# A change to a kernel

A Trainium2 kernel in raw Bass. Each change is traced through the code before it is run; then its result is given, and at the end why.

## The inputs

From the reference program:

~~~python
kernel_name = 'mk_gnn_resnorm_d4_gnn_r16_048ff0'
~~~

The reference program's inputs, by name, type and shape:

~~~text
x: float32 [6250, 256]
src: int32 [106250]
dst: int32 [106250]
edge_weight: float32 [106250]
edge_weight1: float32 [106250, 1]
L0_gnn_weight: float32 [32, 256]
L0_gnn_gamma: float32 [256]
L0_gnn_beta: float32 [256]
L1_gnn_Wq: float32 [256, 256]
L1_gnn_bq: float32 [256]
L1_gnn_Wk: float32 [256, 256]
L1_gnn_bk: float32 [256]
L1_gnn_Wv: float32 [256, 256]
L1_gnn_bv: float32 [256]
L1_gnn_Wo: float32 [256, 256]
L1_gnn_bo: float32 [256]
L2_gnn_W1: float32 [256, 256]
L2_gnn_a1_src: float32 [4, 64]
L2_gnn_a1_dst: float32 [4, 64]
L2_gnn_b1: float32 [256]
L2_gnn_ln_g: float32 [256]
L2_gnn_ln_b: float32 [256]
L2_gnn_W2: float32 [256, 256]
L2_gnn_a2_src: float32 [1, 256]
L2_gnn_a2_dst: float32 [1, 256]
L2_gnn_b2: float32 [256]
L3_gnn_W: float32 [256, 256]
L3_gnn_b: float32 [256]
L3_gnn_gamma: float32 [256]
L3_gnn_beta: float32 [256]
~~~

## The kernel

This version passes the check below. Parts that the changes do not touch are left out, as marked.

~~~python
import concourse.bass as bass
from concourse import mybir
# ... lines 3 to 8 stand in the diff
N, E, D = 6250, 106250, 256
G = 16
T = 832
NB = T // G
FULL, REST = divmod(E, 128)
# ... lines 14 to 20 stand in the diff
MKW = 513
LOOPS2 = 1250
# ... lines 23 to 26 left out
            [1, 1, 1, -1, -1, 1, -1, -1], [1, -1, 1, 1, -1, -1, 1, -1]]
WIDTH = [256, 512, 260, 257, 256]
# ... lines 29 to 34 stand in the diff
    if isinstance(value, int) and value <= 0:
        return
    eng.wait_ge(sem, value)
def gate(eng, sem, value):
    wait(eng, sem, value)
    eng.nop(nofuse=True)
def gnn_kernel(nc, a, out):
    ctx = ExitStack()
    with ctx:
        def sb(name, shape, dt=F32):
            return ctx.enter_context(nc.sbuf_tensor(name, shape, dt))
        def sem(name):
            return ctx.enter_context(nc.semaphore(name))
# ... lines 48 to 54 left out
        q_t = dram("q_t", (NP, D))
# ... lines 56 to 62 left out
        mk1 = dram("mk1", (T, MKW))
        mk4 = dram("mk4", (NB, 4, G, MKW))
# ... lines 65 to 79 stand in the diff
        stage = sb("stage", [128, 4, G], I32)
        mk = sb("mk", [128, 2, MKW])
        sc = sb("sc", [128, 2, 128])
        fw = sb("fw", [128, 128])
        mx = sb("mx", [128, 128])
        m2 = sb("m2", [128, 128])
        dd = sb("dd", [128, 128])
        px = sb("px", [128, 128])
        w8 = sb("w8", [128, 2, G, 8])
        edw = sb("edw", [128, 2, G, 4])
        corr = sb("corr", [128, 2, 4])
# ... lines 91 to 96 stand in the diff
        selc4 = sb("selc4", [128, 384])
        seld8 = sb("seld8", [128, 256])
        seld4 = sb("seld4", [128, 256])
        degm = sb("degm", [1, 128])
# ... lines 101 to 106 left out
        banks = [ctx.enter_context(nc.psum_tensor(f"bank{k}", [128, 512], F32)) for k in range(8)]
        ag, ot, qe, m0, m1 = banks[0:2], banks[2:4], banks[4:6], banks[6], banks[7]
        selc = {H1: selc8, H2: selc4}
        seld = {H1: seld8, H2: seld4}
        at = [0]
        def view(*shape, dt=F32):
            size = 1
            for s in shape:
# ... lines 115 to 121 stand in the diff
                v = v.rearrange("p (u v) -> p u v", u=shape[0])
            if len(shape) == 3:
# ... lines 124 to 135 left out
        at[0] = 0
# ... lines 137 to 145 left out
        at[0] = shared
# ... lines 147 to 153 left out
        as_b = view(256)
        ad_b = view(256)
# ... lines 156 to 162 stand in the diff
        s_rowsdma = sem("lasts_loaded")
        s_prep = sem("prep_rows")
        s_prep_t = sem("prep_transposed")
# ... lines 166 to 174 stand in the diff
                    "mk0", "mk1", "qe", "prod", "red", "qw0", "qw1", "qw2", "qw3")})
            if L == 2:
                p.update({k: sem(f"{k}{L}") for k in ("qeg", "z", "ed0", "ed1")})
# ... lines 178 to 181 left out
        for P in range(5):
# ... lines 183 to 189 left out
            NODE.append({k: sem(f"n_{k}{P}") for k in names})
        s_deg = sem("deg_moved")
        s_sq = sem("to_square_root")
        s_sqd = sem("square_root_taken")
        block = ctx.enter_context(nc.Block())
        nbar = {}
        def barrier(eng):
            k = nbar.get(id(eng), 0) + 1
            nbar[id(eng)] = k
            eng.drain()
# ... lines 200 to 212 stand in the diff
            with eng.Fori(3, NT // 2 - 2) as i:
                body(i, 0)
                body(i, 1)
# ... lines 216 to 224 left out
        def _(sp):
# ... lines 226 to 255 left out
            sp.dma_start(mk1[C6:T, :], mkr[0:T - C6, 6, :]).then_inc(s_mkst, 16)
# ... lines 257 to 261 left out
            sp.wait_ge(s_mkst, 16 * (2 + H1 + H2))
            sp.wait_ge(s_x0, 48)
            barrier(sp)
            mk_of = {1: mk8, 2: mk4, 3: mk1}
            for L in range(5):
# ... lines 267 to 275 stand in the diff
                            .then_inc(p[f"mk{par}"], 16)
                        for k in range(G):
# ... lines 278 to 291 stand in the diff
                bc = lambda v, w: v.rearrange("(o w) -> o w", o=1).to_broadcast([128, w])
                def load(dst_v, src_v):
# ... lines 294 to 338 left out
                def moves(i, off):
                    ok, n, par, use = tile_of(i, off, 0)
                    if ok and resid is not None:
                        wait(sp, q["var"], n - 1)
                        sp.nop(nofuse=True)
                        sp.dma_start(xr[:, par, :], resid[ds(n * 128, 128), :]).then_inc(q[f"xr{par}"], 16)
                    ok, n, par, use = tile_of(i, off, 2)
                    if ok and L != 2:
                        wait(sp, q["xn"], n + 1)
                        sp.nop(nofuse=True)
                        if keep is not None:
                            sp.dma_start(keep[ds(n * 128, 128), :], xn[:, par, :]).then_inc(q[f"st{par}"], 16)
                            if L == 3:
                                sp.dma_start(xs_t[ds(n * 128, 128), :], xs[:, par, :]).then_inc(q[f"ps{par}"], 16)
                        elif not isinstance(n, int) or 128 * (n + 1) <= N:
                            sp.dma_start(out[ds(n * 128, 128), :], xn[:, par, :]).then_inc(q[f"st{par}"], 16)
                        elif 128 * n < N:
                            sp.dma_start(out[128 * n:N, :], xn[0:N - 128 * n, par, :]).then_inc(q[f"st{par}"], 16)
                        else:
                            sp.nop().then_inc(q[f"st{par}"], 16)
                    ok, n, par, use = tile_of(i, off, 4)
                    if ok and L < 3:
                        wait(sp, q["po"], n + 1)
                        sp.nop(nofuse=True)
                        rws = ds(n * 128, 128)
                        if L == 0:
                            sp.dma_start(kv_t[rws, :], po[:, par, 0:512]).then_inc(q[f"ps{par}"], 16)
                            sp.dma_start(q_t[rws, :], po[:, par, 512:768]).then_inc(q[f"ps{par}"], 16)
# ... lines 367 to 380 left out
        def _(pool):
# ... lines 382 to 389 left out
            pool.sem_inc(s_const, 1)
# ... lines 391 to 411 left out
            ones_where(selc4[:, 0:256].rearrange("p (g f) -> p g f", g=4), [[-G, 4], [0, 64]])
            ones_where(selc4[:, 256:384], [[-G, 128]])
# ... lines 414 to 419 stand in the diff
            barrier(pool)
            for L in range(5):
                p, W = PASS[L], WIDTH[L]
                nc.gpsimd.tensor_copy(stage[:, 0, :], src_c[:, 0:G]).then_inc(p["staged"], 1)
                with pool.Fori(0, NB // 4) as i:
                    for s in range(4):
                        nc.gpsimd.tensor_copy(stage[:, (s + 1) % 4, :], src_c[:, ds(i * (4 * G) + (s + 1) * G, G)])\
                            .then_inc(p["staged"], 1)
# ... lines 428 to 439 stand in the diff
                barrier(pool)
                q = NODE[L]
                if L < 3:
                    def clear(i, off):
                        ok, n, par, use = tile_of(i, off, 1)
                        if ok:
                            wait(pool, q["pre"], n + 1)
# ... lines 447 to 453 left out
        def _(act):
            barrier(act)
            for L in range(5):
                p, H = PASS[L], HEADS[L]
                R = G * H
                if H:
# ... lines 460 to 476 stand in the diff
                        wait(act, p["pb"], b + (past(L) + 1))
# ... lines 478 to 484 stand in the diff
                    act.sem_inc(q["ch"], 2)
                if L < 4:
                    act.sem_inc(q["xtc"], 2)
                if L in (0, 1, 4):
                    for m in range({0: 3, 1: 1, 4: 1}[L]):
                        act.wait_ge(q["wt"], m + 1)
# ... lines 491 to 522 left out
                def stages(i, off):
                    ok, n, par, use = tile_of(i, off, 3)
                    if ok and L == 3:
                        wait(act, q["xt"], n + 1)
# ... lines 527 to 529 left out
                    if ok and L < 3:
                        wait(act, q["xt"], n + 1)
                        wait(act, q["pj"], n + 1)
                        act.activation(xt[:, par, :], (m0, m1)[par][:, 0:256], ACT.Copy)\
                            .then_inc(q["xtc"], 1)
                    ok, n, par, use = tile_of(i, off, 0)
                    if ok and L in (0, 4):
                        wait(act, q["y"], n + 1)
# ... lines 538 to 546 left out
                    ok, n, par, use = tile_of(i, off, 4)
                    if ok and L < 3:
                        wait(act, q["pj"], n + 3)
                        wait(act, q[f"ps{par}"], use * 32)
# ... lines 551 to 555 left out
                    ok, n, par, use = tile_of(i, off, 1)
# ... lines 557 to 562 left out
        def _(pe):
            mm = nc.tensor.matmul
            tr = nc.tensor.transpose
            pe.wait_ge(s_const, 2)
            for c in range(21):
# ... lines 568 to 574 left out
                tr(ot[c % 2][:, 0:n], rows_v[0:n, c7, :], ident[0:n, 0:n]).then_inc(s_prep_t, 1)
            barrier(pe)
# ... lines 577 to 649 stand in the diff
                                mm(m1[0:1, 128:128 + R], mx[0:R, 127:128], ident[0:R, 0:R], start=True, stop=True)\
                                    .then_inc(p["row"], 1)
                            if scores and k == 9:
                                gate(pe, p["ch2"], b + (past(L) + 1))
                                mm(m1[0:R, 256:257], rows[0:1, 5, 0:R], ones[0:1, 0:1], start=True, stop=True)
                                mm(m1[0:R, 257:258], rows[0:1, 4, 0:R], ones[0:1, 0:1], start=True, stop=True)\
                                    .then_inc(p["col"], 1)
# ... lines 657 to 675 stand in the diff
                    pe.wait_ge(q["wl"], 16 * {0: 16, 1: 5, 4: 5}[L])
                    for m in range({0: 3, 1: 1, 4: 1}[L]):
# ... lines 678 to 683 left out
                        ins.then_inc(q["wt"], 1)
# ... lines 685 to 699 left out
                pe.sem_inc(q["y"], 2)
                if L < 3:
                    pe.sem_inc(q["pj"], 2)
                def stages(i, off):
                    ok, n, par, use = tile_of(i, off, 0)
                    if ok and L in (1, 2):
                        if isinstance(n, int) and n == 0:
                            pe.wait_ge(q["clr"], 1)
                        wait(pe, q["pre"], n - 1)
# ... lines 709 to 713 left out
                    ok, n, par, use = tile_of(i, off, 3)
# ... lines 715 to 721 left out
                    ok, n, par, use = tile_of(i, off, 1)
                    if ok:
                        pe.wait_ge(q["pre"], n + 1)
                        wait(pe, q["var"], n - 1)
# ... lines 726 to 734 left out
                    ok, n, par, use = tile_of(i, off, 3)
                    if ok and L < 3:
                        pe.wait_ge(q["xtc"], n + 3)
                        wait(pe, q["po"], n - 1)
# ... lines 739 to 756 left out
        def _(dve):
# ... lines 758 to 777 left out
            dve.sem_inc(s_prep, 3)
            for c in range(21):
# ... lines 780 to 783 left out
                v.tensor_copy(dst_v[:, 128 * c7:128 * c7 + n], ot[c % 2][:, 0:n]).then_inc(s_prep_c, 1)
# ... lines 785 to 794 left out
            v.tensor_scalar(cneg_r[:, :], cneg_r[:, :], -BIG, None, ALU.mult)
            v.tensor_scalar(sneg_r[:, :], sneg_r[:, :], -BIG, None, ALU.mult)
            barrier(dve)
# ... lines 798 to 835 stand in the diff
                    if L == 1:
                        dve.sem_inc(p["prod"], 2)
                        dve.sem_inc(p["red"], 2)
                    if L == 2:
# ... lines 840 to 855 stand in the diff
                                ins = v.tensor_reduce(
                                    sv[:, 2 * r:2 * r + 2, :],
                                    prod[:, r % 2, :, :].rearrange("p t (h d) -> p t h d", h=H), AX.X, ALU.add)
                                ins.then_inc(p["red"], 1)
                            for r in range(8):
                                if r % 2 == 0:
                                    ready(2 * r)
# ... lines 863 to 869 stand in the diff
                            reduce(7)
# ... lines 871 to 889 stand in the diff
                        dve.drain()
# ... lines 891 to 897 stand in the diff
                        tail = m1[0:1, 128:128 + R].rearrange("p (h t) -> p h t", h=H)
                        fp = fprev[0:1, 0:H].unsqueeze(2)
                        v.tensor_copy(hv(0)[:, :, 1:G], nb(sneg_r, 1, G - 1))
                        tt(hv(6)[:, :, 0:1], fp, nb(sneg_r, 0, 1), ALU.add)
                        dve.wait_ge(p["row"], b + (past(L) + 1))
                        v.tensor_copy(hv(1), tail)
                        tt(hv(2)[:, :, 0:G - 1], head[:, :, 1:G], nb(cneg_r, 1, G - 1), ALU.add)
                        tt(hv(5)[:, :, 0:1], fp, nb(cneg_r, 0, 1), ALU.add)
                        dve.drain()
                        tt(hv(1)[:, :, 0:1], hv(1)[:, :, 0:1], hv(6)[:, :, 0:1], ALU.max)
                        v.tensor_tensor_scan(out=rows[0:1, 3, 0:R][:, ::-1], data0=rows[0:1, 0, 1:R + 1][:, ::-1],
                                             data1=rows[0:1, 2, 0:R][:, ::-1], initial=-BIG,
                                             op0=ALU.add, op1=ALU.max)
                        dve.drain()
                        v.tensor_tensor_scan(out=rows[0:1, 4, 0:R], data0=rows[0:1, 0, 0:R],
                                             data1=rows[0:1, 1, 0:R], initial=-BIG, op0=ALU.add, op1=ALU.max)
                        dve.drain()
                        tt(rows[0:1, 4, 0:R], rows[0:1, 4, 0:R], rows[0:1, 3, 0:R], ALU.max)
                        dve.drain()
                        tt(hv(5)[:, :, 1:G], hv(4)[:, :, 0:G - 1], nb(cneg_r, 1, G - 1), ALU.add)
# ... lines 918 to 924 stand in the diff
                        v.scalar_tensor_tensor(m2[0:R, :], mk[0:R, par, 129:257], cl[0:R, 0:1], mx[0:R, :],
                                               ALU.add, ALU.max)
                        dve.drain()
                        v.scalar_tensor_tensor(m2[0:R, :], mk[0:R, par, 257:385], cl[0:R, 1:2], m2[0:R, :],
                                               ALU.add, ALU.max)
                        dve.drain()
                        tt(dd[0:R, :], m0[0:R, 0:128], m2[0:R, :], ALU.subtract)
                        tt(cl[0:R, 2:3], cl[0:R, 0:1], m2[0:R, 0:1], ALU.subtract)
                        dve.drain()
                        if L > 1:
# ... lines 935 to 973 stand in the diff
                    dve.wait_ge(q["wl"], 16 * 16)
# ... lines 975 to 982 left out
                    dve.sem_inc(q["w"], 1)
                if L in (1, 2):
# ... lines 985 to 993 left out
                    dve.sem_inc(q["w"], 1)
                if L == 3:
# ... lines 996 to 1005 left out
                    dve.sem_inc(q["w"], 1)
                if L in (0, 4):
                    if L == 4:
                        dve.wait_ge(q["wl"], 16 * 5)
                    def measure(c, par):
# ... lines 1011 to 1015 left out
                        if L == 4:
# ... lines 1017 to 1019 left out
                            dve.sem_inc(q["ch"], 1)
# ... lines 1021 to 1037 left out
                    v.tensor_scalar(bn[:, :, 1], bn[:, :, 1], EPS, None, ALU.add).then_inc(s_sq, 1)
# ... lines 1039 to 1050 left out
                    dve.sem_inc(q["w"], 1)
                if L in (1, 2, 3):
# ... lines 1053 to 1057 left out
                    dve.sem_inc(q["clr"], 1)
                def stages(i, off):
                    ok, n, par, use = tile_of(i, off, 0)
                    if ok and L in (1, 2, 3):
# ... lines 1062 to 1067 left out
                        tt(pre[:, par, :].rearrange("p (k j) -> p k j", k=2), acc[:, 0:2, ds(n * 128, 128)], dn,
                           ALU.mult).then_inc(q["pre"], 1)
                    ok, n, par, use = tile_of(i, off, 1)
                    if ok:
                        dve.wait_ge(q["y"], n + 3)
                        wait(dve, q["xn"], n - 1)
# ... lines 1074 to 1076 left out
                        if L != 2:
                            dve.wait_ge(q[f"xr{par}"], use * 16 + 16)
# ... lines 1079 to 1088 left out
                    ok, n, par, use = tile_of(i, off, 2)
                    if ok:
                        dve.wait_ge(q["std"], n + 1)
                        v.reciprocal(lnst[:, par, 10:11], lnst[:, par, 9:10])
                        if L != 2:
                            wait(dve, q[f"st{par}"], use * 16)
                        if L < 4:
                            wait(dve, q["xt"], n - 1)
# ... lines 1097 to 1107 left out
                        if L == 3:
                            dve.drain()
                            wait(dve, q[f"ps{par}"], use * 16)
# ... lines 1111 to 1135 left out
~~~

## The check

Each version is built for the chip and then run in the instruction-level simulator with its race detector on. The run must end, and the outputs must be finite and agree with the reference within bounds. A version can fail by a data race, a semaphore race, a deadlock, NaN or inf, wrong values, a read of memory that it has not written, or a refusal by the build. The simulator fills memory that was never written with NaN and refuses most reads of bytes that still belong to an earlier tile.

## Change 1, to the kernel above

~~~diff
--- before.py
+++ after.py
@@ -3,6 +3,7 @@
 from contextlib import ExitStack
 F32 = mybir.dt.float32
 I32 = mybir.dt.int32
+BF16 = mybir.dt.bfloat16
 ALU = mybir.AluOpType
 ACT = mybir.ActivationFunctionType
 AX = mybir.AxisListType
@@ -14,7 +15,8 @@
 NT = 50
 NP = NT * 128
 CH, NCH = 250, 25
-RING_USES = 64 * (NB // 2)
+SETS = [4, 2, 4, 4, 4]
+SLOT = [260, 512, 260, 260, 260]
 BIG = 1.0e30
 EPS = 1e-5
 H1, H2 = 8, 4
@@ -29,6 +31,10 @@
 HEADS = [0, H1, H2, 1, 0]
 PLANES = [2, 3, 3, 3, 2]
 ds = bass.ds
+def ring_base(L, k):
+    return sum(64 * (NB // SETS[m]) for m in range(L) if k < 4 * SETS[m])
+def groups_before(L):
+    return sum(4 * NB + (HEADS[m] == 0) for m in range(L))
 def past(L):
     return NB * (L - 1)
 def wait(eng, sem, value):
@@ -65,15 +71,18 @@
         mk8 = dram("mk8", (NB, 8, G, MKW))
         table = [a["x"], kv_t, g1_t, g2_t, xs_t]
         acc = sb("acc", [128, 3, NP])
-        ring = sb("ring", [128, 32, 512])
-        rflat = ring[:, :, :].rearrange("p s w -> p (s w)")
-        oh = sb("oh", [128, 2, G, 128])
-        oht = sb("oht", [128, 2, 4, 128])
-        qw = sb("qw", [128, 4, 256])
+        ring = sb("ring", [128, 64 * 260])
+        rflat = ring[:, :]
+        rings = [ring[:, 0:4 * SETS[L] * 4 * SLOT[L]].rearrange("p (s w) -> p s w", w=SLOT[L]) for L in range(5)]
+        ohc = sb("ohc", [128, 2, 4, 128])
+        ohb = sb("ohb", [128, 2, 4, 128], BF16)
+        oht = sb("oht", [128, 4, 4, 128])
+        qw = sb("qw", [128, 8, 256])
         prod = sb("prod", [128, 2, 2, 256])
         src_c = sb("src_c", [128, T + G], I32)
         rel_c = sb("rel_c", [128, T + G])
         ew_c = sb("ew_c", [128, T + G])
+        rel_s = sb("rel_s", [128, 4, G])
         base_r = sb("base_r", [1, T], I32)
         cneg_r = sb("cneg_r", [1, T])
         sneg_r = sb("sneg_r", [1, T])
@@ -91,6 +100,8 @@
         cl = sb("cl", [128, 4])
         ident = sb("ident", [128, 128])
         iota = sb("iota", [128, 128])
+        ident_b = sb("ident_b", [128, 128], BF16)
+        iota_b = sb("iota_b", [128, 128], BF16)
         ones = sb("ones", [128, 128])
         zeros = sb("zeros", [128, 128])
         selc8 = sb("selc8", [128, 384])
@@ -115,7 +126,7 @@
                 size *= s
             v = rflat[:, at[0]:at[0] + size]
             at[0] += size
-            assert at[0] <= 32 * 512
+            assert at[0] <= 64 * 260
             if dt is not F32:
                 v = v.bitcast(dt)
             if len(shape) == 2:
@@ -156,7 +167,7 @@
         wtmp = view(256)
         xs = view(2, 256)
         bar = sem("bar")
-        s_ring = [sem(f"ring_ready{k}") for k in range(8)]
+        s_ring = [sem(f"ring_ready{k}") for k in range(16)]
         s_const = sem("const_ready")
         s_prep_dma = sem("prep_loaded")
         s_base = sem("base_loaded")
@@ -166,9 +177,10 @@
         s_prep_c = sem("prep_copied")
         s_mkst = sem("masks_stored")
         s_x0 = sem("x0_stored")
+        shared_sems = {k: sem(k) for k in ("staged", "added", "wready")}
         PASS = []
         for L in range(5):
-            p = {k: sem(f"{k}{L}") for k in ("staged", "agg", "added", "wready")}
+            p = {"agg": sem(f"agg{L}"), **shared_sems}
             if L == 1:
                 p.update({k: sem(f"{k}{L}") for k in (
                     "oh", "oht", "ohtc", "s", "st", "ch1", "row", "ch2", "col", "ch3", "px", "pb", "w",
@@ -200,13 +212,19 @@
             eng.sem_inc(bar, 1)
             eng.wait_ge(bar, 5 * k)
             eng.nop(nofuse=True)
-        def softmax_batches(eng, body):
+        def softmax_batches(eng, L, body):
+            U = SETS[L]
+            loops = (NB - 2) // U
             body(0, 0, True, False)
-            with eng.Fori(0, (NB - 2) // 2) as i:
-                body(i * 2 + 1, 1, True, True)
-                body(i * 2 + 2, 0, True, True)
-            body(NB - 1, 1, True, True)
-            body(NB, 0, False, True)
+            with eng.Fori(0, loops) as i:
+                for o in range(1, U + 1):
+                    body(i, o, True, True)
+            for b in range(loops * U + 1, NB):
+                body(0, b, True, True)
+            body(0, NB, False, True)
+        def batch_at(L, i, o):
+            U = SETS[L]
+            return i * U + o, o % U, i + o // U, o % 2, i * (U // 2) + o // 2
         def pipeline(eng, body):
             for m in range(6):
                 body(0, m)
@@ -267,9 +285,10 @@
                 p, H = PASS[L], HEADS[L]
                 if H:
                     mrows = mk_of[L].rearrange("b h t w -> (b h t) w") if L < 3 else mk1
-                    def windows(b, par, scores, sums):
+                    def windows(i, o, scores, sums):
                         if not scores:
                             return
+                        b, _, _, par, _ = batch_at(L, i, o)
                         wait(sp, p["w"], b + (past(L) + 1))
                         sp.nop(nofuse=True)
                         sp.dma_start(mk[0:G * H, par, :], mrows[ds(b * (G * H), G * H), :])\
@@ -278,14 +297,15 @@
                             base = sp.value_load(base_r[0:1, ds(b * G + k, 1)], min_val=0, max_val=N)
                             if L == 1:
                                 if k % 2 == 0:
-                                    wait(sp, p["qe"], b * 8 + k // 2 + 1)
+                                    wait(sp, p["qe"], b * 8 + (k // 2 - 1))
                                     sp.nop(nofuse=True)
-                                sp.dma_start(qw[:, k % 4, :], q_t[ds(base, 128), :]).then_inc(p[f"qw{k % 4}"], 16)
+                                sp.dma_start(qw[:, k % 8, :], q_t[ds(base, 128), :])\
+                                    .then_inc(p[f"qw{k // 2 % 4}"], 16)
                             else:
                                 edt = ed1_t if L == 2 else ed2_t
                                 sp.dma_start(edw[:, par, k, 0:H], edt[ds(base, 128), :])\
                                     .then_inc(p[f"ed{par}"], 16)
-                    softmax_batches(sp, windows)
+                    softmax_batches(sp, L, windows)
                 barrier(sp)
                 q = NODE[L]
                 col = lambda v: v.rearrange("(k p) -> p k", p=128)
@@ -414,6 +434,9 @@
             ones_where(seld8[:, :].rearrange("p (g f) -> p g f", g=8), [[-1, 8], [0, 32]])
             ones_where(seld4[:, :].rearrange("p (g f) -> p g f", g=4), [[-1, 4], [0, 64]])
             nc.gpsimd.memset(degm[:, 0:4], 0.0)
+            pool.drain()
+            nc.gpsimd.tensor_copy(ident_b[:, :], ident[:, :])
+            nc.gpsimd.tensor_copy(iota_b[:, :], iota[:, :])
             nc.gpsimd.memset(acc[:, :, :], 0.0)
             pool.drain()
             pool.sem_inc(s_const, 1)
@@ -428,12 +451,12 @@
                         for g in range(4):
                             pool.wait_ge(p["agg"], i * (4 * G) + (s * G + 4 * g + 4))
                             if g == 0:
-                                pool.wait_ge(p["staged"], i * 4 + (s + 1))
+                                pool.wait_ge(p["staged"], i * 4 + (s + 1 + (NB + 1) * L))
                             pool.nop(nofuse=True)
                             for j in range(4):
-                                slot = (s % 2) * G + 4 * g + j
+                                slot = (s % SETS[L]) * G + 4 * g + j
                                 nc.gpsimd.indirect_dma_start(
-                                    out=ring[:, slot, 0:W], out_offset=None, in_=table[L][:, :],
+                                    out=rings[L][:, slot, 0:W], out_offset=None, in_=table[L][:, :],
                                     in_offset=bass.IndirectOffsetOnAxis(
                                         ap=stage[:, s, 4 * g + j:4 * g + j + 1], axis=0))\
                                     .then_inc(s_ring[slot // 4], 16)
@@ -460,17 +483,26 @@
                     if L == 1:
                         act.sem_inc(p["ohtc"], 2)
                         act.sem_inc(p["w"], 2)
-                    def chain(b, par, scores, sums):
-                        if not scores:
-                            return
+                    def turned(b):
                         for g in range(4):
                             wait(act, p["oht"], b * 4 + (4 * past(L) + g + 1))
                             if L == 1:
-                                wait(act, p["qe"], b * 8 + 2 * g)
-                            else:
-                                wait(act, p["qeg"], b * 4 + (4 * past(L - 1) + g + 1))
-                            act.activation(oht[:, g % 2, :, :], ot[g % 2][:, :].rearrange("p (k j) -> p k j", k=4),
+                                wait(act, p["qe"], b * 8 + (2 * g - 4))
+                            elif g == 0:
+                                wait(act, p["qeg"], b + NB * (L - 2))
+                            act.activation(oht[:, g, :, :],
+                                           ot[g % 2][:, 0:256].bitcast(BF16).rearrange("p (k j) -> p k j", k=4),
                                            ACT.Copy).then_inc(p["ohtc"], 1)
+                    if L > 1:
+                        turned(0)
+                    def chain(i, o, scores, sums):
+                        if not scores:
+                            return
+                        b, _, _, par, _ = batch_at(L, i, o)
+                        if L == 1:
+                            turned(b)
+                        elif not isinstance(b, int) or b + 1 < NB:
+                            turned(b + 1)
                         wait(act, p["ch3"], b + (past(L) + 1))
                         act.activation(px[0:R, :], dd[0:R, :], ACT.Exp)
                         act.activation(cl[0:R, 3:4], cl[0:R, 2:3], ACT.Exp).then_inc(p["px"], 1)
@@ -478,7 +510,7 @@
                         act.activation(w8[:, par, :, 0:H],
                                        m0[:, 128:128 + R].rearrange("p (h t) -> p t h", h=H), ACT.Copy)
                         act.activation(corr[:, par, 0:3], m1[:, 264:267], ACT.Copy).then_inc(p["w"], 1)
-                    softmax_batches(act, chain)
+                    softmax_batches(act, L, chain)
                 barrier(act)
                 q = NODE[L]
                 if L in (0, 4):
@@ -577,73 +609,82 @@
             for L in range(5):
                 p, H, PL = PASS[L], HEADS[L], PLANES[L]
                 R = G * H
-                pe.sem_inc(p["agg"], 32)
-                if L in (1, 2):
-                    pe.sem_inc(p["qe" if L == 1 else "qeg"], 2)
+                pe.sem_inc(p["agg"], G * SETS[L])
+                if L == 1:
+                    pe.sem_inc(p["qe"], 2)
+                rg = rings[L]
                 vo = 256 if L == 1 else 0
-                def add_tile(b, par, k, use):
+                def add_tile(b, rset, k, use):
                     if k % 4 == 0:
-                        pe.wait_ge(p["wready"], b * 4 + k // 4 + 1)
-                    slot = par * G + k
+                        pe.wait_ge(p["wready"], b * 4 + (k // 4 + 1 + groups_before(L)))
+                    slot = rset * G + k
+                    one_hot = ohc[:, k // 4 % 2, k % 4, :]
                     if not H and k % 4 == 0:
-                        pe.wait_ge(s_ring[slot // 4], use * 64 + (64 + RING_USES * L))
-                    pe.wait_ge(p["added"], b * G + k + 1)
+                        pe.wait_ge(s_ring[slot // 4], use * 64 + (64 + ring_base(L, slot // 4)))
+                    pe.wait_ge(p["added"], b * G + (k + 1 + T * L))
                     for c in range(2):
-                        ins = mm(ag[k % 2][:, 128 * c:128 * c + 128], ring[:, slot, vo + 128 * c:vo + 128 * c + 128],
-                                 oh[:, par, k, :], start=True, stop=True)
+                        ins = mm(ag[k % 2][:, 128 * c:128 * c + 128], rg[:, slot, vo + 128 * c:vo + 128 * c + 128],
+                                 one_hot, start=True, stop=True)
                     if H > 1:
-                        ins = mm(ag[k % 2][0:8, 256:384], w8[:, par, k, :], oh[:, par, k, :], start=True, stop=True)
+                        ins = mm(ag[k % 2][0:8, 256:384], w8[:, rset % 2, k, :], one_hot, start=True, stop=True)
                     elif H == 1:
-                        ins = mm(ag[k % 2][:, 256:384], ones[:, :], oh[:, par, k, :], start=True, stop=True)
+                        ins = mm(ag[k % 2][:, 256:384], ones[:, :], one_hot, start=True, stop=True)
                     ins.then_inc(p["agg"], 1)
                 if not H:
-                    with pe.Fori(0, NB // 2) as i:
-                        for par in range(2):
+                    with pe.Fori(0, NB // 4) as i:
+                        for rset in range(4):
                             for k in range(G):
-                                add_tile(i * 2 + par, par, k, i)
+                                add_tile(i * 4 + rset, rset, k, i)
                 else:
-                    def batch(b, par, scores, sums):
+                    def turn(b, g):
+                        pe.wait_ge(p["oh"], b * 4 + (4 * past(L) + g + 1))
+                        pe.wait_ge(p["ohtc"], b * 4 + (4 * past(L) + g + 1))
+                        for j in range(4):
+                            ins = tr(ot[g % 2][:, 64 * j:64 * j + 64].bitcast(BF16), ohb[:, g % 2, j, :],
+                                     ident_b[:, :])
+                        ins.then_inc(p["oht"], 1)
+                    def dest_scores(b, par, ub):
+                        gate(pe, p["ohtc"], b * 4 + (4 * past(L) + 6))
+                        pe.wait_ge(p[f"ed{par}"], ub * 256 + (256 + 128 * past(L - 1)))
+                        gate(pe, p["z"], b + (past(L - 1) + 1))
+                        for k in range(G):
+                            ins = mm(qe[par][:, k * H:k * H + H], oht[:, k // 4, k % 4, :],
+                                     edw[:, par, k, 0:H], start=True, stop=True)
+                        ins.then_inc(p["qeg"], 1)
+                    if L > 1:
+                        for g in range(4):
+                            turn(0, g)
+                        dest_scores(0, 0, 0)
+                    def batch(i, o, scores, sums):
+                        b, _, _, par, _ = batch_at(L, i, o)
+                        c, cset, cu, _, _ = batch_at(L, i, o - 1)
+                        nb, _, _, npar, nub = batch_at(L, i, o + 1)
+                        feed = L > 1 and scores and (not isinstance(b, int) or b + 1 < NB)
                         if scores:
-                            for g in range(5):
-                                if g < 4:
-                                    pe.wait_ge(p["oh"], b * 4 + (4 * past(L) + g + 1))
-                                    pe.wait_ge(p["ohtc"], b * 4 + (4 * past(L) + g + 1))
-                                    for j in range(4):
-                                        ins = tr(ot[g % 2][:, 128 * j:128 * j + 128], oh[:, par, 4 * g + j, :],
-                                                 ident[:, :])
-                                    ins.then_inc(p["oht"], 1)
-                                if g > 0:
-                                    f = g - 1
-                                    gate(pe, p["ohtc"], b * 4 + (4 * past(L) + f + 3))
-                                    if L == 1:
+                            if L == 1:
+                                for g in range(5):
+                                    if g < 4:
+                                        turn(b, g)
+                                    if g > 0:
+                                        f = g - 1
+                                        gate(pe, p["ohtc"], b * 4 + (4 * past(L) + f + 3))
                                         for r in (2 * f, 2 * f + 1):
                                             pe.wait_ge(p["prod"], b * 8 + r + 1)
+                                            pe.wait_ge(p[f"qw{r % 4}"], b * 64 + 32 * (r // 4) + 32)
                                             for j in range(2):
                                                 k = 2 * r + j
-                                                pe.wait_ge(p[f"qw{k % 4}"], b * 64 + 16 * (k // 4) + 16)
                                                 ins = mm(qe[r % 2][:, 256 * j:256 * j + 256],
-                                                         oht[:, f % 2, k % 4, :], qw[:, k % 4, :],
+                                                         oht[:, f, k % 4, :], qw[:, k % 8, :],
                                                          start=True, stop=True)
                                             ins.then_inc(p["qe"], 1)
-                                    else:
-                                        if f == 0:
-                                            if isinstance(b, int):
-                                                pe.wait_ge(p[f"ed{par}"], 256 * (b // 2 + 1) + 128 * past(L - 1))
-                                            else:
-                                                pe.wait_ge(p[f"ed{par}"],
-                                                           b * 128 + (128 * past(L - 1) + (256 if par == 0 else 128)))
-                                            gate(pe, p["z"], b + (past(L - 1) + 1))
-                                        for j in range(4):
-                                            k = 4 * f + j
-                                            ins = mm(qe[par][:, k * H:k * H + H], oht[:, f % 2, j, :],
-                                                     edw[:, par, k, 0:H], start=True, stop=True)
-                                        ins.then_inc(p["qeg"], 1)
                             gate(pe, p["w"], b + (past(L) + 2))
                             gate(pe, p["s"], b + (past(L) + 1))
                             tr(m0[0:R, 0:128], sc[:, par, 0:R], ident[:, :]).then_inc(p["st"], 1)
                         for k in range(G):
                             if sums:
-                                add_tile(b - 1, 1 - par, k, None)
+                                add_tile(c, cset, k, None)
+                            if feed and k in (2, 4, 8, 11):
+                                turn(nb, (2, 4, 8, 11).index(k))
                             if scores and k == 5:
                                 gate(pe, p["ch1"], b + (past(L) + 1))
                                 mm(m1[0:1, 0:R], mx[0:R, 0:1], ident[0:R, 0:R], start=True, stop=True)
@@ -657,19 +698,21 @@
                             if scores and k == 13:
                                 gate(pe, p["px"], b + (past(L) + 1))
                                 tr(m0[:, 128:128 + R], px[0:R, :], ident[0:R, 0:R])
-                                for c in range(3):
+                                for f in range(3):
                                     if H == 1:
-                                        ins = mm(m1[:, 264 + c:265 + c], ones[0:1, :], cl[0:1, 3:4],
+                                        ins = mm(m1[:, 264 + f:265 + f], ones[0:1, :], cl[0:1, 3:4],
                                                  start=True, stop=True)
                                     else:
-                                        add = H == H2 and c == 2
-                                        ins = mm(m1[:, 264 + c:265 + c], selc[H][0:R, 128 * c:128 * c + 128],
+                                        add = H == H2 and f == 2
+                                        ins = mm(m1[:, 264 + f:265 + f], selc[H][0:R, 128 * f:128 * f + 128],
                                                  cl[0:R, 3:4], start=True, stop=not add)
                                         if add:
-                                            ins = mm(m1[:, 264 + c:265 + c], degm[0:1, :], ones[0:1, 0:1],
+                                            ins = mm(m1[:, 264 + f:265 + f], degm[0:1, :], ones[0:1, 0:1],
                                                      start=False, stop=True)
                                 ins.then_inc(p["pb"], 1)
-                    softmax_batches(pe, batch)
+                        if feed:
+                            dest_scores(nb, npar, nub)
+                    softmax_batches(pe, L, batch)
                 barrier(pe)
                 q = NODE[L]
                 if L in (0, 1, 4):
@@ -798,38 +841,39 @@
             for L in range(5):
                 p, H, PL = PASS[L], HEADS[L], PLANES[L]
                 R = G * H
-                dve.sem_inc(p["added"], 2)
-                def add_window(b, par, k):
+                if L == 0:
+                    dve.sem_inc(p["added"], 2)
+                rg = rings[L]
+                def add_window(b, k):
                     base = dve.value_load(base_r[0:1, ds(b * G + k, 1)], min_val=0, max_val=N)
                     win = acc[:, 0:PL, ds(base, 128)]
-                    dve.wait_ge(p["agg"], b * G + (k + 33))
-                    dve.wait_ge(p["added"], b * G + (k + 2))
+                    dve.wait_ge(p["agg"], b * G + (k + 1 + G * SETS[L]))
+                    dve.wait_ge(p["added"], b * G + (k + 2 + T * L))
                     tt(win, win, ag[k % 2][:, 0:128 * PL].rearrange("p (c j) -> p c j", c=PL), ALU.add)\
                         .then_inc(p["added"], 1)
-                def one_hots(b, par, g, weight):
+                def one_hots(rel, g, weight):
                     for k in range(4 * g, 4 * g + 4):
                         if weight is None:
-                            ins = v.tensor_scalar(oh[:, par, k, :], iota[:, :], rel_c[:, ds(b * G + k, 1)], None,
-                                                  ALU.is_equal)
+                            ins = v.tensor_scalar(ohc[:, g % 2, k % 4, :], iota[:, :], rel(k), None, ALU.is_equal)
                         else:
-                            ins = v.tensor_scalar(oh[:, par, k, :], iota[:, :], rel_c[:, ds(b * G + k, 1)],
+                            ins = v.tensor_scalar(ohc[:, g % 2, k % 4, :], iota[:, :], rel(k),
                                                   weight(k), ALU.is_equal, ALU.mult)
                     return ins
                 if not H:
-                    def hots(b, par, g):
+                    def hots(b, g):
                         wt = (lambda k: ew_c[:, ds(b * G + k, 1)]) if L == 0 else None
-                        one_hots(b, par, g, wt).then_inc(p["wready"], 1)
-                    hots(0, 0, 0)
-                    with dve.Fori(0, NB // 2) as i:
-                        for par in range(2):
-                            b = i * 2 + par
+                        one_hots(lambda k: rel_c[:, ds(b * G + k, 1)], g, wt).then_inc(p["wready"], 1)
+                    hots(0, 0)
+                    with dve.Fori(0, NB // 4) as i:
+                        for u in range(4):
+                            b = i * 4 + u
                             for g in range(4):
                                 if g < 3:
-                                    hots(b, par, g + 1)
+                                    hots(b, g + 1)
                                 else:
-                                    hots(b + 1, 1 - par, 0)
+                                    hots(b + 1, 0)
                                 for k in range(4 * g, 4 * g + 4):
-                                    add_window(b, par, k)
+                                    add_window(b, k)
                 else:
                     if L == 2:
                         dve.sem_inc(p["z"], 2)
@@ -840,16 +884,21 @@
                         v.memset(w8[:, :, :, :], 1.0)
                     v.memset(fprev[:, :], -BIG)
                     v.memset(rows[:, :, :], -2.0 * BIG)
-                    def scores_of(b, par):
-                        for g in range(4):
-                            one_hots(b, par, g, None).then_inc(p["oh"], 1)
+                    def keep_rel(b, rset):
+                        v.tensor_copy(rel_s[:, rset, :], rel_c[:, ds(b * G, G)])
+                    def hots_to_turn(b, rset, g):
+                        wait(dve, p["oht"], b * 4 + (4 * past(L) + g - 1))
+                        for k in range(4 * g, 4 * g + 4):
+                            ins = v.tensor_scalar(ohb[:, g % 2, k % 4, :], iota_b[:, :],
+                                                  rel_s[:, rset, k:k + 1], None, ALU.is_equal)
+                        ins.then_inc(p["oh"], 1)
+                    def scores_of(b, rset, use, par):
+                        if L == 1:
+                            for g in range(4):
+                                hots_to_turn(b, rset, g)
                         sv = sc[:, par, 0:R].rearrange("p (h t) -> p t h", h=H)
                         def ready(k):
-                            if isinstance(b, int):
-                                dve.wait_ge(s_ring[par * 4 + k // 4], 64 * (b // 2 + 1) + RING_USES * L)
-                            else:
-                                dve.wait_ge(s_ring[par * 4 + k // 4],
-                                            b * 32 + ((64 if par == 0 else 32) + RING_USES * L))
+                            dve.wait_ge(s_ring[rset * 4 + k // 4], use * 64 + (64 + ring_base(L, rset * 4 + k // 4)))
                         if L == 1:
                             def reduce(r):
                                 dve.wait_ge(p["prod"], b * 8 + (r + 3))
@@ -863,7 +912,7 @@
                                 dve.wait_ge(p["qe"], b * 8 + (r + 3))
                                 dve.wait_ge(p["red"], b * 8 + (r + 1))
                                 tt(prod[:, r % 2, :, :], qe[r % 2][:, :].rearrange("p (t w) -> p t w", t=2),
-                                   ring[:, par * G + 2 * r:par * G + 2 * r + 2, 0:256], ALU.mult)\
+                                   rg[:, rset * G + 2 * r:rset * G + 2 * r + 2, 0:256], ALU.mult)\
                                     .then_inc(p["prod"], 1)
                                 if r:
                                     reduce(r - 1)
@@ -871,19 +920,16 @@
                         else:
                             for k in range(0, G, 4):
                                 ready(k)
-                            dve.wait_ge(p["qeg"], b * 4 + (4 * past(L - 1) + 6))
+                            dve.wait_ge(p["qeg"], b + (NB * (L - 2) + 1))
                             tt(sv, qe[par][:, 0:R].rearrange("p (t h) -> p t h", h=H),
-                               ring[:, par * G:par * G + G, 256:256 + H], ALU.add).then_inc(p["z"], 1)
+                               rg[:, rset * G:rset * G + G, 256:256 + H], ALU.add).then_inc(p["z"], 1)
                             dve.drain()
                             v.scalar_tensor_tensor(sc[:, par, 0:R], sc[:, par, 0:R], 0.2, sc[:, par, 0:R],
                                                    ALU.mult, ALU.max)
                         dve.drain()
                         dve.sem_inc(p["s"], 1)
-                    def ch1(b, par):
-                        if isinstance(b, int):
-                            dve.wait_ge(p[f"mk{par}"], 16 * (b // 2 + 1) + 8 * past(L))
-                        else:
-                            dve.wait_ge(p[f"mk{par}"], b * 8 + (8 * past(L) + (16 if par == 0 else 8)))
+                    def ch1(b, par, ub):
+                        dve.wait_ge(p[f"mk{par}"], ub * 16 + (16 + 8 * past(L)))
                         dve.wait_ge(p["st"], b + (past(L) + 1))
                         v.tensor_tensor_scan(out=fw[0:R, :], data0=mk[0:R, par, 0:128], data1=m0[0:R, 0:128],
                                              initial=-BIG, op0=ALU.add, op1=ALU.max)
@@ -891,7 +937,7 @@
                         v.tensor_tensor_scan(out=mx[0:R, ::-1], data0=mk[0:R, par, 1:129][:, ::-1],
                                              data1=fw[0:R, ::-1], initial=-BIG, op0=ALU.add, op1=ALU.max)\
                             .then_inc(p["ch1"], 1)
-                    def ch2(b, par):
+                    def ch2(b, par, ub):
                         hv = lambda k: rows[0:1, k, 0:R].rearrange("p (h t) -> p h t", h=H)
                         nb = lambda r_, o, n: r_[0:1, ds(b * G + o, n)].unsqueeze(1).to_broadcast([1, H, n])
                         head = m1[0:1, 0:R].rearrange("p (h t) -> p h t", h=H)
@@ -918,7 +964,7 @@
                         v.tensor_copy(fp, hv(4)[:, :, G - 1:G])
                         dve.drain()
                         dve.sem_inc(p["ch2"], 1)
-                    def ch3(b, par):
+                    def ch3(b, par, ub):
                         dve.wait_ge(p["col"], b + (past(L) + 1))
                         v.tensor_copy(cl[0:R, 0:2], m1[0:R, 256:258])
                         dve.drain()
@@ -935,39 +981,51 @@
                             tt(dd[0:R, :], dd[0:R, :], mk[0:R, par, 385:513], ALU.add)
                             dve.drain()
                         dve.sem_inc(p["ch3"], 1)
-                    def weigh(b, par, g):
+                    def weigh(rset, par, g):
+                        rel = lambda k: rel_s[:, rset, k:k + 1]
                         if H == 1:
+                            ins = one_hots(rel, g, lambda k: w8[:, par, k, 0:1])
+                        else:
+                            one_hots(rel, g, None)
+                            o = 256 if L == 1 else 0
                             for k in range(4 * g, 4 * g + 4):
-                                ins = v.tensor_scalar(oh[:, par, k, :], oh[:, par, k, :], w8[:, par, k, 0:1], None,
-                                                      ALU.mult)
-                        else:
-                            o = 256 if L == 1 else 0
-                            for k in range(4 * g, 4 * g + 4, 1):
-                                vv = ring[:, par * G + k, o:o + 256].rearrange("p (h d) -> p h d", h=H)
+                                vv = rg[:, rset * G + k, o:o + 256].rearrange("p (h d) -> p h d", h=H)
                                 wv = w8[:, par, k, 0:H].unsqueeze(2).to_broadcast([128, H, 256 // H])
                                 ins = tt(vv, vv, wv, ALU.mult)
                         ins.then_inc(p["wready"], 1)
-                    def batch(b, par, scores, sums):
+                    ahead = 1 if L == 1 else 2
+                    for m in range(ahead):
+                        keep_rel(m, m)
+                    dve.drain()
+                    if L > 1:
+                        for g in range(4):
+                            hots_to_turn(0, 0, g)
+                    def batch(i, o, scores, sums):
+                        b, rset, use, par, ub = batch_at(L, i, o)
+                        c, cset, _, cp, _ = batch_at(L, i, o - 1)
                         if scores:
-                            scores_of(b, par)
+                            scores_of(b, rset, use, par)
                         if sums:
-                            c, cp = b - 1, 1 - par
                             dve.wait_ge(p["w"], c + (past(L) + 3))
                             base = dve.value_load(base_r[0:1, ds(c * G, 1)], min_val=0, max_val=N)
                             colv = acc[:, 0:3, ds(base, 1)]
-                            dve.wait_ge(p["added"], c * G + 2)
+                            dve.wait_ge(p["added"], c * G + (2 + T * L))
                             tt(colv, colv, corr[:, cp, 0:3].unsqueeze(2), ALU.mult)
-                            weigh(c, cp, 0)
+                            weigh(cset, cp, 0)
                             dve.drain()
                         for g in range(4):
+                            if L > 1 and scores and (not isinstance(b, int) or b + 1 < NB):
+                                hots_to_turn(b + 1, (rset + 1) % 4, g)
                             if sums:
                                 if g < 3:
-                                    weigh(c, cp, g + 1)
+                                    weigh(cset, cp, g + 1)
                                 for k in range(4 * g, 4 * g + 4):
-                                    add_window(c, cp, k)
-                            if scores:
-                                (ch1, ch2, ch3, lambda b_, p_: None)[g](b, par)
-                    softmax_batches(dve, batch)
+                                    add_window(c, k)
+                            if scores and g == 2 and (not isinstance(b, int) or b + ahead < NB):
+                                keep_rel(b + ahead, (rset + ahead) % SETS[L])
+                            if scores and g < 3:
+                                (ch1, ch2, ch3)[g](b, par, ub)
+                    softmax_batches(dve, L, batch)
                 barrier(dve)
                 q = NODE[L]
                 if L == 0:
~~~

### Trace

1. Hunks in order.
- Header: BF16, `SETS=[4,2,4,4,4]`, `SLOT`, `ring_base`, `groups_before`.
- Buffers: `ring` is [128, 16640] with views `rings`. `oh` is split into `ohc` (fp32) and `ohb` (bf16), `oht` has 4 slots, `qw` 8; `rel_s`, `ident_b`, `iota_b` are new. `stage` is untouched.
- Semaphores: 16 `s_ring`; `staged`, `added`, `wready` are shared by all passes.
- `softmax_batches` and `batch_at`: new loop and indices.
- SP: `qe` wait, `qw` slots and semaphores.
- Pool: bf16 constants, `staged` offset, `s % SETS[L]`.
- ACT: `turned`, one batch ahead for L>1.
- PE: `turn`, `dest_scores`, bf16 transposes, counts.
- DVE: `hots_to_turn`, `keep_rel`, `weigh`, counts.

2. Space and views. NB=52. Four sets need 64\*260=16640 elements; two sets need 32\*512=16384, so both fit. Touched buffers before: 65536+16384+4096+4096=90112 B. After: 66560+4096+2048+8192+8192+256+512=89856 B. Usage falls by 256 B. Eight ring semaphores are added; fifteen per-pass ones become three.

3. Loop cover. U=4: `loops`=12, bodies 0, 1..48, 49..51, then 52. U=2: 25 trips cover 1..50, then 51 and 52. In trip i=3, o=4: b=16, rset 0, use 4, par 0, ub 8=b//2. With i=0, o=51: rset 3, use 12, ub 25. The previous batch at o=1 gives o=0, which is also right.

4. Ring counts. Each use adds 4\*16=64. `ring_base(2,3)` = 64\*13+64\*26 = 2496; `ring_base(2,9)` = 832, because L=1 never touches semaphores 8 to 15. Pool issues batch b, group g after `agg` >= 16b+4g+4. PE begins with 16\*SETS, so batch b-SETS has finished that group. Slots are safe in both forms.

5. Is `stage` still deep enough? Pool writes batch b+1's offsets at the start of trip b, into the slot batch b-3 used. With two sets, the last `agg` wait of trip b-1 (16b, less 32) proved batches through b-3 consumed. With four sets it proves only batches through b-5. Full gather completion for b-3 is therefore no longer proved. The remaining order is `staged`: trip b-1 waited for the copy of batch b-1, a Pool instruction following the DMAs of trip b-3. By the Trainium skill's GPSIMD and DMA pages, Q7 cores compute the descriptors of a Pool DMA, and an instruction completes only when all eight cores are done. If offsets are read at descriptor generation, that wait orders the reads before the overwrite. If a checker keeps the offset operand live until the gather lands, this is a race. The Trainium skill does not say which. The risk stays open.

6. Shared counters. `staged`: 1+52 per pass, matching `(NB + 1) * L`. `wready`: 208, plus 1 where HEADS is 0 because `hots(b + 1, 0)` also runs at b=51; `groups_before` matches. `added`: 2 once, then 832 per pass. Tile n needs n+1 on PE (tile n-2 drained) and n+2 on DVE. Both match T\*L.

7. `ohc`. Slot g%2 is rewritten for group g+1 after DVE has issued the windows of group g-1, each waiting on `agg` for its tile. At a batch change, groups 2 and 3 of the previous batch have passed the same waits. `weigh` increments on the last of its in-order instructions. Closed.

8. L=1 query path. SP at tile k needs pair 8b+k/2-4 complete; `qe` starts at 2, so the value is 8b+k/2-1, as written. Pair r loads 32 onto `qw{r%4}` and PE waits 64b+32(r//4)+32. `oht[g]` reuse needs 2+8(b-1)+2g+2 = 8b+2g-4, as written. The DVE's group 2 and 3 one-hots need turns 0 and 1, which PE issues before needing new products. No cycle.

9. bf16 transpose. Input, identity and output are all bf16; each output is 128 unit-step elements in 64 words, an even run on a word boundary, which the Trainium skill's PSUM page gives as landing correctly. ACT may read any dtype from PSUM. Values 0 to 127 are exact in bf16. Pool drains before copying `ident` and `iota`, and its later drain precedes `s_const`.

10. L>1 counts. `qeg` now adds one per batch with no seed: ACT waits b+NB(L-2) before overwriting `oht`, DVE waits one more. `ohtc` at 4b+4\*past+6 covers all four copies plus the seed 2. `ed` per parity is 26\*256=6656 per pass, equal to 128\*52. `z` at b+1 with seed 2 covers batch b-2 on `qe[par]`.

11. Can the lookahead deadlock? In body b, DVE forms hots 0, does windows 0..3 and ch1; hots 1, windows 4..7, ch2; hots 2, windows 8..11, ch3; hots 3. PE turns after tiles 2, 4, 8 and 11. Turn 1 needs ch1, already fed by `st`; turn 2 needs ch2, fed by `row` at k=5. Turn 3 needs ch3, fed by `col` at k=9. ACT copies all four turns, then waits ch3 and provides `px` before k=13. `dest_scores(b+1)` needs SP's edw, released by `w` of b-1. All lead backward. At b=51 `feed`, ACT and DVE guards agree.

12. `rel_s`. L=1 at g=2 overwrites the slot of batch b-1. Its last reader, `weigh(cset, cp, 3)`, was issued just before, and windows 8..11 intervene, each waiting on the previous window's `added`. For L>1 the slot belonged to b-2, whose weighing ended in body b-1. New contents pass through the drains of ch3 before use. The first copies have an explicit drain. Closed.

13. Banks. `ot[g%2]` is rewritten only after ACT's copy from two groups earlier; `qe[par]` after `z`. The `m0`/`m1` order is unchanged, and `for f in range(3)` avoids shadowing `c`.

14. Counts, space and dependency order close. The riskiest access is the rewrite of `stage` under four ring sets, ordered by `staged` only up to descriptor generation. A pass is the likelier forecast, with a data race on `stage` as the main alternative.

Verdict before the run: it passes the check (chance of passing: 64 in 100).

### Result

The version failed with a data race.

~~~text
RaceCondition: Single-core race (core 0)
WRITE(stage) without proper synchronization with prior op READ(stage) that updates ring_ready0 to 16, but this WRITE only waited on ring_ready0 >= 0.
Prior Instruction I-6399 :  PL DMACopy out=[dt.float32@ring_set:[[16640, 128], [1, 256]]] in=[dt.float32@in_x_set:[[256, 6250], [1, 256]], dt.int32@stage_set:[[64, 128], [1, 1]], R[Pool_last_index_6397]] queue=qPoolDynamic mode=Copy oob_is_err=True cce_op=AluOpType.bypass single_packet=False ant_dge_precooked=False  update:S[ring_ready0]+=16
Current Instruction I-6599 :  PL TensorCopy out=[dt.int32@stage_set:[[64, 128], [1, 16]]] in=[dt.int32@src_c_set:R[Pool_tmp_6604][[848, 128], [1, 16]]]  update:S[staged]++1
~~~

## Trying a fix

Step 5 found this: I-6599 is the batch 4 copy into `stage` slot 0, I-6399 a batch 0 gather whose `ring_ready0` completion is unproved. The copy needs that proof; waiting at the trip's end keeps four ring sets and leaves pass 1 without an extra wait.

~~~diff
--- before.py
+++ after.py
@@ -447,6 +447,4 @@
                 with pool.Fori(0, NB // 4) as i:
                     for s in range(4):
-                        nc.gpsimd.tensor_copy(stage[:, (s + 1) % 4, :], src_c[:, ds(i * (4 * G) + (s + 1) * G, G)])\
-                            .then_inc(p["staged"], 1)
                         for g in range(4):
                             pool.wait_ge(p["agg"], i * (4 * G) + (s * G + 4 * g + 4))
@@ -461,4 +459,8 @@
                                         ap=stage[:, s, 4 * g + j:4 * g + j + 1], axis=0))\
                                     .then_inc(s_ring[slot // 4], 16)
+                        if SETS[L] == 4:
+                            pool.wait_ge(p["agg"], i * (4 * G) + (s * G + 2 * G))
+                        nc.gpsimd.tensor_copy(stage[:, (s + 1) % 4, :], src_c[:, ds(i * (4 * G) + (s + 1) * G, G)])\
+                            .then_inc(p["staged"], 1)
                 barrier(pool)
                 q = NODE[L]
~~~

At the end of trip b, `agg` at 16b+32 less the seed 64 proves batches through b-3 consumed, hence their gathers landed. In pass 1 the existing 16b+16 less 32 proves b-2. Consuming b-3 needs rings only through b-2, already issued, so no cycle appears. `staged` still reaches b+1 before trip b, and no space is added. A second fault hidden behind the early stop is the main risk. Chance of passing: 70 in 100.

The patched version passed the check.

The run confirms that the detector accepts the new order and that the check ends without a second fault; the patched version was not run on a chip. The patch cures the fault and keeps the four ring sets. It gives up copying the offsets ahead of the current batch's gathers. In the passes with four sets it also holds groups 0 to 2 of the next batch for all 16 tiles of batch b-3, where group 0 alone would need four. Pool could instead wait on that batch's ring semaphores.

## Why change 1 failed

By the message and the patched run, the detector holds a gather's read of `stage` open until its completion is proved, here by a wait for its ring semaphore, directly or through another engine. The `staged` wait does not count.

Before the change the seed of 32 left 16 tiles for PE to finish behind Pool's `agg` wait of 48, and those tiles had waited for the gathers.

Chip harm is unclear: the skill pages have Q7 cores compute the descriptors, and when the offsets are last read is not settled here.

The trace in hindsight. Step 5 found the place and the right arithmetic, then left the matter open on "If offsets are read at descriptor generation", and step 14's "dependency order close" was false for `stage`. The assumption was that `staged`, which counts Pool copies, might release a DMA's operand. The printed code gives each gather one completion signal, `.then_inc(s_ring[slot // 4], 16)`, and the DMA page names the completion semaphore as the ordering an author has. Step 7 names the wrong slot: group g+1 is written to slot (g+1)%2, that of group g-1, and the order it gives holds for that slot. The patched version restores the protection of `stage` through `agg` and leaves the seed as the change set it. The sums in steps 2, 4 and 6 hold on recount.

To carry over. When a ring is deepened by raising a credit seed, recompute for every other buffer the same waits protected, here the gather offsets in `stage`, which completed accesses they still prove. The semaphore of a later compute instruction on the issuing engine does not stand in for the DMA's own completion.
